# A change to a kernel

A Trainium2 kernel in raw Bass. Each change is traced through the code before it is run; then its result is given, and at the end why.

## The inputs

The reference program's inputs, by name, type and shape:

~~~text
L0_attn_x: float32 [16, 512, 128]
L0_attn_Wq: float32 [128, 128]
L0_attn_bq: float32 [128]
L0_attn_Wk: float32 [128, 128]
L0_attn_bk: float32 [128]
L0_attn_Wv: float32 [128, 128]
L0_attn_bv: float32 [128]
L0_attn_Wo: float32 [128, 128]
L0_attn_bo: float32 [128]
L0_ffn_shared_up: float32 [2, 64, 128]
L0_ffn_shared_down: float32 [2, 128, 64]
L0_ffn_routed_up: float32 [16, 64, 128]
L0_ffn_routed_down: float32 [16, 128, 64]
L0_ffn_router_w: float32 [16, 128]
L1_attn_qw: float16 [128, 128]
L1_attn_kw: float16 [128, 128]
L1_attn_vw: float16 [128, 128]
L1_attn_ow: float16 [128, 128]
L1_ffn_router_w: float32 [128, 8]
L1_ffn_router_b: float32 [8]
L1_ffn_w1: float32 [8, 128, 1024]
L1_ffn_w2: float32 [8, 512, 128]
~~~

## The kernel

This version passes the check below. Parts that the changes do not touch are left out, as marked.

~~~python
from contextlib import ExitStack
import numpy as np
import concourse.bass as bass
from concourse import mybir
ALU = mybir.AluOpType
ACT = mybir.ActivationFunctionType
F32 = mybir.dt.float32
F16 = mybir.dt.float16
BF16 = mybir.dt.bfloat16
I32 = mybir.dt.int32
U32 = mybir.dt.uint32
AX_X = mybir.AxisListType.X
P = 128
B, L, D = 16, 512, 128
NT = L // P
H, HD = 16, 8
G = H // 4
MROW = 4 * HD
NR0, TOPK, ED = 16, 4, 64
NC = 1 + NR0 * ED // P
KVW = 2 * D + 1 + NR0
E1, F1 = 8, 512
FC = F1 // P
CAP = B * L + P
NTILE = B * NT + E1
RING = 4
U = 4
LAG, AHEAD = 2, 4
NTAB = LAG + NTILE + AHEAD
EPS = 1e-5
EPS_Z = 1e-4
BIG = 256.0
NSENT = 4
K_ID, K_NEG, K_BD, K_TRI, K_ONE, K_SINB, K_COSB, K_RC, K_RS, K_W, K_SC, K_BH, K_E, K_J = range(14)
WIDTHS = [P, P, P, P, P, L, L, L, L, 1, 2 * NT, H, 3 * E1 + 1, NTAB]
KO = np.concatenate([[0], np.cumsum(WIDTHS)]).astype(int)
def constants():
    f = np.float32
    t = np.zeros((P, int(KO[-1])), f)
    def put(k, v):
        t[:, KO[k]:KO[k + 1]] = v
    i = np.arange(P)
    put(K_ID, np.eye(P))
    put(K_NEG, np.where(i[None, :] > i[:, None], -1e10, 0.0))
    put(K_BD, (i[:, None] // HD == i[None, :] // HD))
    put(K_BH, (i[:, None] // HD == np.arange(H)[None, :]))
    put(K_TRI, (i[:, None] < i[None, :]))
    put(K_ONE, 1.0)
    idx = (f(np.pi / 2) * np.arange(1, L + 1, dtype=f) / f(L)).astype(f)
    put(K_SINB, np.sin(idx).astype(f)[None, :])
    put(K_COSB, np.cos(idx).astype(f)[None, :])
    sc = np.stack([np.sin(idx).reshape(NT, P).T, np.cos(idx).reshape(NT, P).T], 1).astype(f)
    put(K_SC, sc.reshape(P, 2 * NT))
    inv = (f(1.0) / np.power(f(10000.0), np.arange(0, HD, 2, dtype=f) / f(HD))).astype(f)
    ang = (np.arange(L, dtype=f)[None, :] * inv[(i % HD) // 2][:, None]).astype(f)
    put(K_RC, np.cos(ang))
    put(K_RS, np.sin(ang) * np.where(i % 2 == 0, -1.0, 1.0)[:, None])
    put(K_W, np.where(i == MROW, BIG, np.where(i == MROW + 1, 1.0, 0.0))[:, None])
    put(K_E, np.concatenate([np.arange(E1) * CAP, E1 - np.arange(E1), np.arange(E1 + 1)])[None, :].astype(f))
    put(K_J, (np.arange(NTAB) - LAG)[None, :])
    return t
class Flow:
    def __init__(self, nc, plan):
        self.nc, self.plan, self.seen = nc, plan, {}
        self.base, self.n, self.sems, self.events = {}, {}, {}, {}
        self.loop, self.turn, self.turns = None, None, 1
    def sem(self, name, handle, credit):
        self.sems[name], self.base[name], self.n[name] = handle, credit, 0
        if credit:
            self.nc.sync.nop().then_inc(handle, credit)
    def mark(self, ins, name, sem, by=1):
        ins.then_inc(self.sems[sem], by)
        self.n[sem] += by
        self.events[name] = (sem, self.loop, self.base[sem] + self.n[sem])
        if self.loop:
            self.seen[(self.loop, name)] = (sem, self.n[sem])
    def same(self, name, other):
        self.events[name] = self.events[other]
        if self.loop:
            self.seen[(self.loop, name)] = self.seen[(self.loop, other)]
    def value(self, name):
        maybe, name = name.startswith("?"), name.lstrip("?")
        if self.loop:
            if name in self.events and self.events[name][1] == self.loop:
                return (*self.events[name][::2], True)
            if (self.loop, name) in self.plan:
                sem, k = self.plan[(self.loop, name)]
                return sem, self.base[sem] - self.plan[(self.loop, "total", sem)] + k, True
        if name not in self.events:
            assert not self.plan or maybe, name
            return None, 0, False
        return (*self.events[name][::2], False)
    def wait(self, eng, *names):
        most = {}
        for name in filter(None, names):
            sem, const, turns = self.value(name)
            if sem and (sem not in most or most[sem] < (turns, const)):
                most[sem] = turns, const
        for i, (sem, (turns, const)) in enumerate(most.items()):
            if i and eng is self.nc.sync:
                eng.sem_inc(self.junk, 1)
            step = self.plan.get((self.loop, "total", sem), 1)
            eng.wait_ge(self.sems[sem], self.turn * step + const if turns else const)
    def all(self, eng, *sems):
        for s in sems:
            eng.wait_ge(self.sems[s], self.base[s] + self.n[s])
    def enter(self, loop, turn, turns):
        for s in self.n:
            self.base[s] += self.n[s]
            self.n[s] = 0
        self.loop, self.turn, self.turns = loop, turn, turns
    def leave(self):
        for s in self.n:
            self.seen[(self.loop, "total", s)] = self.n[s]
            rest = (self.turns - 1) * self.n[s]
            self.events = {k: (es, None, v + rest) if es == s and lo == self.loop else (es, lo, v)
                           for k, (es, lo, v) in self.events.items()}
            self.base[s] += self.turns * self.n[s]
            self.n[s] = 0
        self.loop = None
def program(nc, io, plan):
    pe, act, dve, pool, sp = nc.tensor, nc.scalar, nc.vector, nc.gpsimd, nc.sync
    fl = Flow(nc, plan)
    ctx = ExitStack()
    with ctx:
        where = [ctx]
        def sb(name, shape, dt=F32):
            return where[-1].enter_context(nc.sbuf_tensor(name, shape, dt))
        def sem(name, credit=1024):
            fl.sem(name, ctx.enter_context(nc.semaphore("s_" + name)), credit)
        junk = ctx.enter_context(nc.semaphore("s_junk"))
# ... lines 132 to 137 left out
        for s in ("scatter", "gather0", "gather1"):
            sem(s, 0)
        def alone(eng):
            eng.sem_inc(junk, 1)
        M, W = fl.mark, fl.wait
        X = sb("X", [P, B * NT, D])
        kc = sb("kc", [P, int(KO[-1])])
        base = sb("base", [P, E1])
        slots = sb("slots", [P, B * NT])
        pmax = sb("pmax", [P, B * NT])
        zeros = sb("zeros", [P, D])
        def k(i):
            return kc[:, int(KO[i]):int(KO[i + 1])]
        ident = k(K_ID)
        even = sb("even", [P, 2, H, L], F16)
        w1 = even[:, :, :, :].rearrange("p s h l -> p (s h l)").bitcast(F32)
        share = sb("share", [P, (NC - 1) * L])
        w2 = share
        where.append(ctx.enter_context(ExitStack()))
        wq = sb("wq", [P, D])
        wkv = sb("wkv", [P, KVW])
# ... lines 159 to 173 left out
        oneb = sb("oneb", [P, P], BF16)
        neghalf = sb("neghalf", [P, NT])
        st = sb("st", [P, NT, 6])
        mv = sb("mv", [P, NT, 2])
# ... lines 178 to 193 left out
        sm = sb("sm", [P, 3, NT])
        e0 = sb("e0", [P, NT, NR0])
        px = sb("px", [P, NT, NR0 + NSENT])
        top = sb("top", [P, NT, 8])
        rest = sb("rest", [P, NT, NR0 + NSENT])
        gate = sb("gate", [P, NT, NR0])
        hid = sb("hid", [P, NC, L])
        yT = sb("yT", [P, L])
        gT = yT[0:NR0, :]
        xh, xl = parts[:, 0, :], parts[:, 1, :]
        rb = sb("rb", [P, L])
        qkh = sb("qkh", [P, 2, L], F16)
        qkl = sb("qkl", [P, 2, L], F16)
        lg1 = sb("lg1", [P, NT, E1])
        s1 = sb("s1", [P, 5, NT])
        e1 = sb("e1", [P, NT, E1])
        p1 = sb("p1", [P, NT, E1])
        oh = sb("oh", [P, NT, E1])
        ohb = sb("ohb", [P, NT, E1], BF16)
        rk = sb("rk", [P, NT, E1])
        slotu = sb("slotu", [P, NT], U32)
        qp = [even[:, 0], sb("qp1", [P, H, L], F16)]
        kp = [even[:, 1], sb("kp1", [P, H, L], F16)]
        vp = [sb(f"vp{i}", [P, NT, H, 2 * HD + 1], F16) for i in range(2)]
        nm = sb("nm", [P, 2, NT, 4])
        mt = sb("mt", [P, 2, NT, 2, 4], F16)
        mrow = sb("mrow", [8, 2, L], F16)
        pt = sb("pt", [P, RING, L])
        ph = sb("ph", [P, 4, L], F16)
        pl = sb("pl", [P, 4, L], F16)
        rsum = sb("rsum", [P, NT, 4])
        mlow = sb("mlow", [P, NT, 4, HD])
        merged = sb("merged", [P, NT, H, HD])
        mT = sb("mT", [P, L])
        PS = ctx.enter_context(nc.psum_tensor("PS", [P, 8, L], F32))
        S0, ST0, PV0, WK0 = 0, 2, 4, 6
        x_d = io["x"].rearrange("b (t p) d -> p b t d", p=P)
        out_d = io["out"].rearrange("b (t p) d -> p b t d", p=P)
        relay = {n: nc.dram_tensor("relay_" + n, [2, H, HD, L], F16, kind="Internal").ap() for n in "qk"}
        gate_d = nc.dram_tensor("gate_rows", [NR0, L], F32, kind="Internal").ap()
        xs_d = nc.dram_tensor("xs", [(E1 + 1) * CAP, D], F32, kind="Internal").ap()
        ys_d = nc.dram_tensor("ys", [(LAG + NTILE) * P, D], F32, kind="Internal").ap()
        M(sp.dma_start(X[:, 0:NT, :], x_d[:, 0]), "x", "in", 16)
        for i, (dst, src) in enumerate((
                (kc[:, :], io["consts"]), (wkv[:, :], io["wkv"]), (bkv[:, :], io["bkv"]), (wq[:, :], io["wq"]),
                (wo[:, :], io["wo"]), (cols[:, :], io["cols"]), (up[:, :], io["up"]), (down[:, :, :], io["down"]),
                (qk16[:, :], io["qk16"]), (v16[:, :], io["v16"]), (o16[:, :], io["o16"]), (rw1[:, :], io["rw1"]),
                (rb1[:, :], io["rb1"]))):
            M((act if i % 2 else sp).dma_start(dst, src), "weights", "w", 16)
        for e in (pe, act, dve, pool):
            W(e, "weights", "x")
        M(sp.dma_start(X[:, NT:, :], x_d[:, 1:].rearrange("p b t d -> p (b t) d")), "all x", "rest in", 16)
        act.copy(identb[:, :], ident)
        act.copy(identh[:, :], ident)
        act.copy(negb[:, :], k(K_NEG))
        act.copy(trib[:, :], k(K_TRI))
        act.copy(oneb[:, :], k(K_ONE))
        M(act.copy(wo1[:, :], o16[:, :]), "casts", "act")
        pool.memset(neghalf[:, :], -0.5)
        pool.memset(zeros[:, :], 0.0)
        pool.memset(px[:, :, NR0:], -1.0)
        M(pool.memset(vp[0][:, :, :, HD:HD + 1], 1.0), "fills", "pool")
        M(pool.memset(vp[1][:, :, :, HD:HD + 1], 1.0), "fills", "pool")
        M(dve.tensor_copy(base[:, :], kc[:, int(KO[K_E]):int(KO[K_E]) + E1]), "base", "dve")
        for i in range(2):
            for n, tile in (("q", qp[i]), ("k", kp[i])):
                M(dve.memset(tile[:, :, :].rearrange("p h l -> p (h l)").bitcast(F32), 0.0), f"{n} zero {i}", "dve")
            W(act, f"k zero {i}")
            M(act.copy(kp[i][MROW:MROW + 2, :, :].rearrange("p h l -> p (h l)"),
                       kc[MROW:MROW + 2, int(KO[K_W]):int(KO[K_W]) + 1].to_broadcast([2, H * L])), "k ones", "act")
        for e in (pe, act, dve, pool, sp):
            W(e, "casts", "fills", "base", "k ones", "q zero 1")
        ring = [0, "?none", "?none", None]
        def bank(hold=False):
            i = 1 - ring[3] if ring[3] is not None else ring[0]
            ring[0] = 1 - i
            if hold:
                ring[3] = i
            return i, ring[1 + i], PS[:, WK0 + i, :]
        def norm(n, xt, *free):
            alone(dve)
            for t in range(NT):
                m = dve.bn_stats(st[:, t, :], xt[:, t, :])
            M(m, n + "stats", "dve")
            W(dve, n + "stats")
            alone(dve)
            for t in range(NT):
                m = dve.bn_aggr(mv[:, t, :], st[:, t, :])
            M(m, n + "mean", "dve")
            W(pool, n + "mean")
            alone(pool)
            M(pool.tensor_scalar(ve[:, :], mv[:, :, 1], EPS, None, ALU.add), n + "var", "pool")
            W(pool, n + "var")
            M(pool.tensor_tensor(rstd[:, :], ve[:, :], neghalf[:, :], ALU.pow), n + "rstd", "pool")
            yield 3
            W(dve, n + "rstd", *free)
            for t in range(NT):
                m = dve.tensor_scalar(xn[:, t, :], xt[:, t, :], mv[:, t, 0:1], rstd[:, t:t + 1],
                                      ALU.subtract, ALU.mult)
            M(m, n + "xn", "dve")
            yield 2
        def softmax(n, src, width, ex, out):
            M(dve.tensor_reduce(sm[:, 0, :], src, AX_X, ALU.max), n + "mx", "dve")
            W(dve, n + "mx")
            M(dve.tensor_tensor(ex, src, sm[:, 0, :].unsqueeze(2).to_broadcast([P, NT, width]), ALU.subtract),
              n + "sub", "dve")
            W(act, n + "sub")
            M(act.activation(ex, ex, ACT.Exp), n + "exp", "act")
            yield 3
            W(dve, n + "exp")
            M(dve.tensor_reduce(sm[:, 1, :], ex, AX_X, ALU.add), n + "sum", "dve")
            W(dve, n + "sum")
            M(dve.reciprocal(sm[:, 2, :], sm[:, 1, :]), n + "rs", "dve")
            W(dve, n + "rs")
            M(dve.tensor_tensor(out, ex, sm[:, 2, :].unsqueeze(2).to_broadcast([P, NT, width]), ALU.mult),
              n + "p", "dve")
            W(dve, n + "p")
        def turn(n, src, free):
            i, used, ps = bank()
            W(pe, free, used)
            for t in range(NT):
                m = pe.transpose(ps[:, t * P:(t + 1) * P], src(t), ident)
            M(m, n, "pe")
            return i, ps
        def up_product(c):
            i, used, ps = bank()
            W(pe, used)
            M(pe.matmul(ps, up[:, c * P:(c + 1) * P], xnT[:, :], start=True, stop=True), f"up mm {c}", "pe")
            W(act, f"up mm {c}", "?downs")
            M(act.copy(hid[:, c, :], ps), f"up {c}", "act")
            ring[1 + i] = f"up {c}"
        def first_part(b):
            xt = X[:, bass.ds(b * NT, NT), :]
            yield from norm("0 ", xt, "?0 xnT mm", "?1 xnT mm", "?sorted")
            i, ps = turn("0 xnT mm", lambda t: xn[:, t, :], "0 xn")
            W(act, "0 xnT mm", "?logits mm")
            M(act.copy(xnT[:, :], ps), "0 xnT", "act")
            ring[1 + i] = "0 xnT"
            yield 1.5
            for t in range(NT):
# ... lines 334 to 337 left out
                W(dve, f"kvr mm {t}", "?gated all")
                M(dve.tensor_tensor(kvr[:, t, :], ps[:, 0:KVW], bkv[:, :], ALU.add), f"kvr {t}", "dve")
                ring[1 + i] = f"kvr {t}"
                W(dve, f"kvr {t}")
                for s in range(2):
                    m = dve.tensor_scalar(ks[:, t, s, :], kvr[:, t, 0:D], 0.0,
                                          k(K_SC)[:, s * NT + t:s * NT + t + 1], ALU.max, ALU.mult)
                M(m, f"k sin cos {t}", "dve")
                yield 0.6
# ... lines 347 to 350 left out
            M(pe.matmul(ps, wq[:, :], xnT[:, :], start=True, stop=True), "q mm", "pe")
            W(act, "q mm", "?q sin cos", "?low 1")
            M(act.activation(qT[:, :], ps, ACT.Relu, bias=cols[:, 0:1]), "q", "act")
            ring[1 + i] = "q"
            W(pool, "q")
            pool.tensor_tensor(qs[:, 0, :], qT[:, :], k(K_SINB), ALU.mult)
            M(pool.tensor_tensor(qs[:, 1, :], qT[:, :], k(K_COSB), ALU.mult), "q sin cos", "pool")
            yield 0.3
            up_product(4)
# ... lines 360 to 368 left out
            for s in range(2):
                dve.tensor_tensor(kvm[:, s, 0:D], ps[:, s * 256:s * 256 + D], k(K_BD), ALU.mult)
                m = dve.tensor_scalar(kvm[:, s, D:], k(K_BH), ps[:, s * 256 + D:s * 256 + D + 1], None, ALU.mult)
            M(m, "kv", "dve")
            ring[1 + i] = "kv"
            yield 1
            up_product(5)
            yield 1
            yield from softmax("r0 ", kvr[:, :, 2 * D + 1:], NR0, e0[:, :, :], px[:, :, 0:NR0])
            alone(dve)
            for t in range(NT):
                m = dve.max(top[:, t, :], px[:, t, 0:NR0])
            M(m, "top", "dve")
            W(dve, "top")
            M(dve.memset(top[:, :, TOPK:], -1.0), "top four", "dve")
            W(dve, "top four")
            alone(dve)
            for t in range(NT):
                m = dve.match_replace(rest[:, t, :], top[:, t, :], px[:, t, :], 0.0)
            M(m, "rest", "dve")
            W(dve, "rest", "?gT mm")
            M(dve.tensor_tensor(gate[:, :, :], px[:, :, 0:NR0], rest[:, :, 0:NR0], ALU.subtract), "gate", "dve")
            up_product(6)
            yield 2
# ... lines 393 to 434 left out
            yield 1
        def second_part(b, par):
            xt = X[:, bass.ds(b * NT, NT), :]
            W(sp, f"?scores {par}")
# ... lines 439 to 469 left out
            W(dve, "xh")
            M(dve.tensor_tensor(xl[:, :], ps, xh[:, :], ALU.subtract), "xl", "dve")
            ring[1 + i] = "xl"
            yield 2.5
# ... lines 474 to 479 left out
            M(dve.tensor_tensor(lg1[:, :, :], ps[:, 0:NT * E1].rearrange("p (t e) -> p t e", t=NT),
                                rb1[:, :].unsqueeze(1).to_broadcast([P, NT, E1]), ALU.add), "logits", "dve")
            ring[1 + i] = "logits"
            yield 1
            for n in range(2):
                got = []
                for s in range(2):
# ... lines 487 to 492 left out
                    got.append((i, ps))
                W(dve, f"qk mm {n}0", "?low 1", "?low 0")
                dve.tensor_tensor(ra[:, :], got[0][1], k(K_RC), ALU.mult)
                W(dve, f"qk mm {n}1")
                M(dve.tensor_tensor(rb[:, :], got[1][1], k(K_RS), ALU.mult), f"rope {n}", "dve")
                for i, _ in got:
                    ring[1 + i] = f"rope {n}"
                W(pool, f"rope {n}", "?high 1", "?high 0")
                M(pool.tensor_tensor(ra[:, :], ra[:, :], rb[:, :], ALU.add), "rotated", "pool")
                yield 2.5
                W(act, "rotated", "?relay out k", "?relay out q")
                M(act.copy(qkh[:, n, :], ra[:, :]), f"high {n}", "act")
                W(dve, f"high {n}", "?relay out k", "?relay out q")
                M(dve.tensor_tensor(qkl[:, n, :], ra[:, :], qkh[:, n, :], ALU.subtract), f"low {n}", "dve")
                W(sp, f"low {n}", "?relayed in")
                for c, src in enumerate((qkh, qkl)):
                    M(sp.dma_start(relay["qk"[n]][c], src[:, n, :]), "relay out " + "qk"[n], "relay " + "qk"[n], 16)
                yield 1
            for n, name in enumerate("qk"):
                W(sp, f"relay out {name}")
                for c in range(4):
                    src = relay[name][(c // 2, c % 2)[n]].rearrange("h d l -> d h l")
                    M(sp.dma_start((qp, kp)[n][par][c * HD:(c + 1) * HD, :, :], src), "relayed in", "relay in", 16)
            i, used, ps = bank()
            W(pe, "xl", used)
# ... lines 518 to 523 left out
            v = ps.rearrange("p (t h d) -> p t h d", t=NT, h=H)
            M(act.copy(vp[par][:, :, :, 0:HD], v), "v high", "act")
            W(dve, "v high", f"?pv {par}")
            M(dve.tensor_tensor(vp[par][:, :, :, HD + 1:], v, vp[par][:, :, :, 0:HD], ALU.subtract), f"v {par}", "dve")
            ring[1 + i] = f"v {par}"
            yield 1
# ... lines 530 to 533 left out
            W(dve, "p max")
            desc = kc[:, int(KO[K_E]) + E1:int(KO[K_E]) + 2 * E1].unsqueeze(1).to_broadcast([P, NT, E1])
            M(dve.tensor_tensor(rk[:, :, :], p1[:, :, :], s1[:, 3, :].unsqueeze(2).to_broadcast([P, NT, E1]),
                                ALU.is_equal), "is max", "dve")
            W(dve, "is max")
            M(dve.tensor_tensor(rk[:, :, :], rk[:, :, :], desc, ALU.mult), "order", "dve")
            W(dve, "order")
            M(dve.tensor_reduce(s1[:, 4, :], rk[:, :, :], AX_X, ALU.max), "first", "dve")
            W(dve, "first", "?ranks mm")
            first = s1[:, 4, :].unsqueeze(2).to_broadcast([P, NT, E1])
            dve.tensor_tensor(ohb[:, :, :], first, desc, ALU.is_equal)
            M(dve.tensor_tensor(oh[:, :, :], first, desc, ALU.is_equal), "one hot", "dve")
# ... lines 546 to 556 left out
            M(dve.tensor_tensor(rk[:, :, :], ps[:, 0:NT * E1].rearrange("p (t e) -> p t e", t=NT),
                                base[:, :].unsqueeze(1).to_broadcast([P, NT, E1]), ALU.add), "rows", "dve")
            W(dve, "rows")
            M(dve.tensor_tensor(base[:, :], base[:, :], ps[:, NT * E1:(NT + 1) * E1], ALU.add), "base", "dve")
            ring[1 + i] = "base"
            M(dve.tensor_tensor(rk[:, :, :], rk[:, :, :], oh[:, :, :], ALU.mult), "row of its", "dve")
            W(dve, "row of its")
            sl = slots[:, bass.ds(b * NT, NT)]
            M(dve.tensor_reduce(s1[:, 2, :], rk[:, :, :], AX_X, ALU.add), "slot", "dve")
            W(dve, "slot", "?sorted")
            dve.tensor_copy(sl, s1[:, 2, :])
            M(dve.tensor_copy(slotu[:, :], s1[:, 2, :]), "slots", "dve")
            W(pool, "slots")
            alone(pool)
            for t in range(NT):
                M(pool.indirect_dma_start(xs_d, bass.IndirectOffsetOnAxis(ap=slotu[:, t:t + 1], axis=0),
                                          xn[:, t, :], None), "sorted", "scatter", 16)
                yield 1
        S_UNITS = [((0, 1, 2, 3), 0), ((0, 1), 1), ((2, 3), 1)] + [((j,), t) for t in (2, 3) for j in range(4)]
        sring = [0]
        VW = 2 * HD + 1
        HIGH_ON_POOL = ()
        LOW_ON_POOL = ()
        def max_unit(par, g, n):
            heads, qt = S_UNITS[n]
            N = (qt + 1) * P
            i = sring[0]
            sring[0] ^= 1
            ps = PS[:, S0 + i, :]
            W(pe, f"?max bank {i}", n == 0 and "relayed in", n == 0 and "cleared")
            for m, j in enumerate(heads):
                pe.matmul(ps[:, m * N:(m + 1) * N], qp[par][:, 4 * g + j, qt * P:(qt + 1) * P],
                          kp[par][:, 4 * g + j, 0:N], start=(m == 0), stop=False, skip_group_check=True)
            nh = len(heads)
            sc = ps[:, 0:nh * N].rearrange("p (j c) -> p j c", j=nh)
            m = pe.matmul(sc[:, :, qt * P:], identb[:, :], negb[:, :].unsqueeze(1).to_broadcast([P, nh, P]),
                          start=False, stop=True, skip_group_check=True)
            M(m, f"max mm {n}", "pe")
            W(dve, f"max mm {n}")
            M(dve.tensor_reduce(nm[:, g % 2, qt, heads[0]:heads[0] + nh], sc, AX_X, ALU.max, negate=True),
              f"max bank {i}", "dve")
        def max_parts(g):
            W(dve, f"?m mm {g % 2}", "max bank 0", "max bank 1")
            M(dve.tensor_scalar(mt[:, g % 2, :, 0, :], nm[:, g % 2, :, :], 1.0 / BIG, None, ALU.mult), "m high", "dve")
            W(dve, "m high")
            M(dve.scalar_tensor_tensor(out=mt[:, g % 2, :, 1, :], in0=mt[:, g % 2, :, 0, :], scalar=-BIG,
                                       in1=nm[:, g % 2, :, :], op0=ALU.mult, op1=ALU.add), "m low", "dve")
        def max_rows(par, g):
            i, used, ps = bank()
            ps = ps.bitcast(F16)
            W(pe, "m low", used)
            alone(pe)
            for t in range(NT):
                m = pe.transpose(ps[0:8, t * P:(t + 1) * P], mt[:, g % 2, t, :, :].rearrange("p a b -> p (a b)"),
                                 identh[:, :])
            M(m, f"m mm {g % 2}", "pe")
            W(act, f"m mm {g % 2}", f"?m in {g % 2}")
            M(act.copy(mrow[:, g % 2, :], ps[0:8, 0:L]), "m row", "act")
            ring[1 + i] = "m row"
            W(act, "m row")
            for c in range(2):
                M(act.dma_start(qp[par][MROW + c:MROW + c + 1, 4 * g:4 * g + 4, :], mrow[4 * c:4 * c + 4, g % 2, :]),
                  f"m in {g % 2}", f"m{g % 2}", 16)
        PAIR = [[(0, 0, 0)], [(0, 1, 0), (0, 3, 384)], [(1, 0, 0)], [(1, 1, 0), (1, 3, 384)], [(0, 2, 0), (1, 2, 256)]]
        NS = 5 * H // 2
        def score_slot(par, u):
            g = u // 10
            i = u % 2
            ps = PS[:, ST0 + i, :]
            W(pe, f"?exp {(u - 2) % 4}", u % 10 == 0 and f"m in {g % 2}")
            for j, kt, o in PAIR[u % 5]:
                h = u // 5 * 2 + j
                pe.matmul(ps[:, o:o + L - kt * P], kp[par][:, h, kt * P:(kt + 1) * P], qp[par][:, h, kt * P:],
                          start=(o == 0), stop=False, skip_group_check=True)
            step = PAIR[u % 5][-1][2]
            d = ps.rearrange("p (a c) -> p a c", c=P)
            d = d[:, 0:step // P + 1:step // P, :] if step else d[:, 0:1, :]
            n = 2 if step else 1
            m = pe.matmul(d, negb[:, :], identb[:, :].unsqueeze(1).to_broadcast([P, n, P]),
                          start=False, stop=True, skip_group_check=True)
            M(m, "st mm" if u < NS - 1 else f"scores {par}", "pe")
            W(act, "st mm" if u < NS - 1 else f"scores {par}", f"?p low {(u - RING) % 4}", f"?pv slot {u % 4}")
            m = act.activation(pt[:, u % RING, :], ps, ACT.Exp, scale=1.0 / SCALE)
            if u in HIGH_ON_POOL:
                M(m, f"exp {u % 4}", "act")
                W(pool, f"exp {u % 4}", f"?pv slot {u % 4}")
                M(pool.tensor_copy(ph[:, u % 4, :], pt[:, u % RING, :]), f"p high {u % 4}", "pool")
            else:
                M(act.activation(ph[:, u % 4, :], ps, ACT.Exp, scale=1.0 / SCALE), f"exp {u % 4}", "act")
                fl.same(f"p high {u % 4}", f"exp {u % 4}")
            e, n = (pool, "pool") if u in LOW_ON_POOL else (dve, "dve")
            W(e, f"p high {u % 4}", f"?pv slot {u % 4}")
            M(e.tensor_tensor(pl[:, u % 4, :], pt[:, u % RING, :], ph[:, u % 4, :], ALU.subtract), f"p low {u % 4}", n)
        def value_slot(par, u):
            g = u // 10
            W(pe, f"p low {u % 4}", u == 0 and f"v {par}", u % 10 == 0 and f"?heads {g % 2}")
            for j, kt, o in PAIR[u % 5]:
                h = u // 5 * 2 + j
                for qt in range(kt, NT):
                    at = (qt * 4 + h % 4) * VW
                    c = o + (qt - kt) * P
                    pe.matmul(PS[:, PV0 + g % 2, at:at + VW], ph[:, u % 4, c:c + P], vp[par][:, kt, h, :],
                              start=(u % 10 == 0 and qt == 0), stop=False, skip_group_check=True)
                    m = pe.matmul(PS[:, PV0 + g % 2, at:at + VW], pl[:, u % 4, c:c + P], vp[par][:, kt, h, :],
                                  start=False, stop=(kt == qt), skip_group_check=True)
            M(m, f"pv slot {u % 4}", "pe")
            if u == NS - 1:
                fl.same(f"pv {par}", f"pv slot {u % 4}")
        def heads_out(g):
            o = PS[:, PV0 + g % 2, 0:16 * VW].rearrange("p (t j c) -> p t j c", t=NT, j=4)
            W(dve, f"pv slot {(10 * g + 9) % 4}", f"?heads {(g + 1) % 2}", g == 0 and "?mT mm")
            M(dve.reciprocal(rsum[:, :, :], o[:, :, :, HD]), "r sum", "dve")
            W(dve, "r sum")
            r = rsum[:, :, :].unsqueeze(3).to_broadcast([P, NT, 4, HD])
            m = merged[:, :, 4 * g:4 * g + 4, :]
            dve.tensor_tensor(mlow[:, :, :, :], o[:, :, :, HD + 1:], r, ALU.mult)
            M(dve.tensor_tensor(m, o[:, :, :, 0:HD], r, ALU.mult), "products", "dve")
            W(dve, "products")
            M(dve.tensor_tensor(m, m, mlow[:, :, :, :], ALU.add), f"heads {g % 2}", "dve")
        burst, BURST = [], 10
        UNITS, PARTS, ROWS = (1, 1), 6, 7
        TAIL = 1
        VLAG = 3
        def attention(b, par, following):
            xt = X[:, bass.ds(b * NT, NT), :]
            nxt = []
            for u in range(NS + VLAG):
                if VLAG <= u < NS:
                    score_slot(par, u)
                if u >= NS and following is not None:
                    score_slot(following, u - NS)
                if u % 10 == 0 and u < NS - 10:
                    nxt = [(par, u // 10 + 1, n) for n in range(len(S_UNITS))]
                if u == NS - 11 and following is not None:
                    nxt = [(following, 0, n) for n in range(len(S_UNITS))]
                for a in nxt[:UNITS[0]]:
# ... lines 693 to 695 left out
                if u >= VLAG:
                    value_slot(par, u - VLAG)
                n = UNITS[1] + (burst.pop() if burst else 0)
                for a in nxt[:n]:
                    max_unit(*a)
# ... lines 701 to 703 left out
                if u < NS - 10 and u % 10 == ROWS:
                    max_rows(par, u // 10 + 1)
                if u == NS - 11 + PARTS and following is not None:
                    max_parts(0)
                if u == NS - 11 + ROWS and following is not None:
                    max_rows(following, 0)
                if u >= VLAG and (u - VLAG) % 10 == 9:
                    heads_out((u - VLAG) // 10)
                yield
            for _ in range(TAIL):
                yield
            i, ps = turn("mT mm", lambda t: merged[:, t, :, :].rearrange("p h d -> p (h d)"), f"heads {(G - 1) % 2}")
            W(act, "mT mm", "?out mm")
            M(act.copy(mT[:, :], ps), "mT", "act")
            ring[1 + i] = "mT"
            yield
            i, used, ps = bank()
            W(pe, "mT", used)
            for t in range(NT):
                m = pe.matmul(ps[:, t * P:(t + 1) * P], mT[:, t * P:(t + 1) * P], wo1[:, :], start=True, stop=True)
            M(m, "out mm", "pe")
            W(dve, "out mm")
            M(dve.tensor_tensor(xt, xt, ps.rearrange("p (t d) -> p t d", t=NT), ALU.add), "x2", "dve")
            ring[1 + i] = "x2"
            yield
        def together(main, *sides):
            sides = [[gen, total, lo, hi, 0] for gen, total, lo, hi in sides if gen]
            at = 0
            for _ in main:
                at += 0.5
                for s in sides:
                    gen, total, lo, hi, done = s
                    while s[0] and s[4] * (hi - lo) < (at - lo) * total:
                        got = next(gen, None)
                        if got is None:
                            s[0] = None
                        else:
                            s[4] += got
            for s in sides:
                s[4] += sum(s[0] or ())
                assert abs(s[1] - s[4]) < 0.1, s[4]
        def attend(b, par, more=2):
            together(attention(b, par, 1 - par if more else None),
                     (second_part(b + 1, 1 - par) if more else None, WAIT2, FIRST2, CUT),
                     (first_part(b + 2) if more == 2 else None, WAIT1, CUT, LAST))
        WAIT1, WAIT2, CUT = 23.7, 47.4, 22
        LAST, FIRST2 = NS + VLAG + 1, 0
        for part in first_part(0), second_part(0, 0):
            for _ in part:
                pass
        W(dve, "all x")
        for _ in first_part(1):
            pass
        for n in range(len(S_UNITS)):
            max_unit(0, 0, n)
        max_parts(0)
        max_rows(0, 0)
        for u in range(VLAG):
            score_slot(0, u)
        engines = ("pe", "act", "dve", "pool")
        dmas = ("rest in", "gate out", "gate in", "relay q", "relay k", "relay in", "clear", "m0", "m1", "scatter")
        for e in (pe, act, dve, pool, sp):
            fl.all(e, *engines, *dmas)
            alone(e)
        with nc.Fori(0, B // 2 - 1) as it:
            fl.enter("batches", it, B // 2 - 1)
            ring[:] = fl.plan.get("ring", ring)
            ring[0] = 0
            for par in range(2):
                attend(it * 2 + par, par)
            fl.seen["ring"] = list(ring)
            fl.leave()
        attend(B - 2, 0, 1)
        W(sp, "scores 0")
        M(sp.dma_start(w1, io["w1"]), "w1", "w1", 16)
        W(sp, "gated all", "q sin cos", "attn", "attn mm", "gate")
        M(sp.dma_start(w2[:, :], io["w2"]), "w1", "w1", 16)
        attend(B - 1, 1, 0)
        for e in (pe, act, dve, pool, sp):
            fl.all(e, *engines, *dmas)
            alone(e)
        where.pop().close()
        where.append(ctx.enter_context(ExitStack()))
        ti = sb("ti", [P, 4, E1 + 1], I32)
        tf = sb("tf", [P, 6, E1 + 1])
        yrow = sb("yrow", [P, B * NT])
        ystep = sb("ystep", [P, B * NT])
        ja = sb("ja", [P, E1 + 1, NTAB])
        jb = sb("jb", [P, E1 + 1, NTAB])
        jr = sb("jr", [P, 4, NTAB])
        ji = sb("ji", [P, 3, NTAB], I32)
        xsb = sb("xsb", [P, U, D])
        xsT = sb("xsT", [P, 2, P])
# ... lines 797 to 800 left out
        E = kc[:, int(KO[K_E]):int(KO[K_E]) + E1]
        idx9 = kc[:, int(KO[K_E]) + 2 * E1:int(KO[K_E + 1])]
        step = [0]
        def D_(ins):
            step[0] += 1
            M(ins, f"chain {step[0]}", "dve")
            W(dve, f"chain {step[0]}")
        M(dve.tensor_copy(ti[:, 0, 0:E1], base[:, :]), "zero rows", "dve")
        D_(dve.tensor_tensor(tf[:, 0, 0:E1], base[:, :], E, ALU.subtract))
        D_(dve.tensor_scalar(tf[:, 0, 0:E1], tf[:, 0, 0:E1], float(P - 1), None, ALU.add))
        D_(dve.tensor_copy(ti[:, 1, 0:E1], tf[:, 0, 0:E1]))
        D_(dve.tensor_scalar(ti[:, 2, 0:E1], ti[:, 1, 0:E1], 7, None, ALU.arith_shift_right))
        D_(dve.tensor_copy(tf[:, 1, 0:E1], ti[:, 2, 0:E1]))
        D_(dve.memset(tf[:, 2, 0:1], 0.0))
        for e in range(E1):
            D_(dve.tensor_tensor(tf[:, 2, e + 1:e + 2], tf[:, 2, e:e + 1], tf[:, 1, e:e + 1], ALU.add))
        D_(dve.memset(tf[:, 3, :], 1e9))
        D_(dve.tensor_copy(tf[:, 3, 0:E1], tf[:, 2, 1:E1 + 1]))
        jj = k(K_J).unsqueeze(1).to_broadcast([P, E1 + 1, NTAB])
        def over_j(v):
            return v.unsqueeze(2).to_broadcast([P, E1 + 1, NTAB])
        D_(dve.tensor_tensor(ja[:, :, :], jj, over_j(tf[:, 2, :]), ALU.is_ge))
        D_(dve.tensor_tensor(jb[:, :, :], jj, over_j(tf[:, 3, :]), ALU.is_lt))
        D_(dve.tensor_tensor(ja[:, :, :], ja[:, :, :], jb[:, :, :], ALU.mult))
        by_j = ja[:, :, :].rearrange("p e j -> p j e")
        D_(dve.tensor_tensor(jb[:, :, :], ja[:, :, :], over_j(idx9), ALU.mult))
        D_(dve.tensor_reduce(jr[:, 0, :], jb[:, :, :].rearrange("p e j -> p j e"), AX_X, ALU.add))
        D_(dve.tensor_tensor(jb[:, :, :], ja[:, :, :], over_j(tf[:, 2, :]), ALU.mult))
        D_(dve.tensor_reduce(jr[:, 1, :], jb[:, :, :].rearrange("p e j -> p j e"), AX_X, ALU.add))
        D_(dve.tensor_tensor(jr[:, 1, :], k(K_J), jr[:, 1, :], ALU.subtract))
        D_(dve.tensor_scalar(jr[:, 1, :], jr[:, 1, :], float(P), None, ALU.mult))
        D_(dve.scalar_tensor_tensor(out=jr[:, 2, :], in0=jr[:, 0, :], scalar=float(CAP), in1=jr[:, 1, :],
                                    op0=ALU.mult, op1=ALU.add))
        D_(dve.tensor_scalar(jr[:, 3, :], jr[:, 2, :], float(E1 * CAP), None, ALU.min))
        D_(dve.tensor_scalar(jr[:, 0, :], jr[:, 0, :], float(E1 - 1), float(2 * F1), ALU.min, ALU.mult))
        D_(dve.tensor_copy(ji[:, 0, :], jr[:, 0, :]))
        D_(dve.tensor_scalar(ji[:, 1, :], ji[:, 0, :], 1, None, ALU.arith_shift_right))
        D_(dve.tensor_copy(ji[:, 2, :], jr[:, 3, :]))
        M(dve.memset(act1[:, :, :], 0.0), "tables", "dve")
        D_(dve.tensor_scalar(tf[:, 4, 0:E1], tf[:, 2, 0:E1], float(P), None, ALU.mult))
        D_(dve.tensor_tensor(tf[:, 4, 0:E1], tf[:, 4, 0:E1], E, ALU.subtract))
        D_(dve.tensor_scalar(yrow[:, :], slots[:, :], float(LAG * P), None, ALU.add))
        for e in range(1, E1):
            D_(dve.tensor_tensor(tf[:, 5, 0:1], tf[:, 4, e:e + 1], tf[:, 4, e - 1:e], ALU.subtract))
            D_(dve.tensor_scalar(ystep[:, :], slots[:, :], float(e * CAP), tf[:, 5, 0:1], ALU.is_ge, ALU.mult))
            D_(dve.tensor_tensor(yrow[:, :], yrow[:, :], ystep[:, :], ALU.add))
        M(pool.memset(aT[:, :, :], 0.0), "no aT", "pool")
        W(sp, "zero rows")
        for e in range(E1):
            row = sp.value_load(ti[0:1, 0, e:e + 1], min_val=0, max_val=E1 * CAP - P)
            M(sp.dma_start(xs_d[bass.ds(row, P), :], zeros[:, :]), "pad", "pad", 16)
        M(sp.dma_start(xs_d[E1 * CAP:E1 * CAP + P, :], zeros[:, :]), "pad", "pad", 16)
        W(sp, "pad", "tables")
        W(pe, "tables", "w1", "no aT")
        W(act, "tables", "no aT")
        HB, TB, XB, YB = 0, 4, 5, 6
        def load(u, col):
            W(sp, f"?xsT mm {u}")
            row = sp.value_load(ji[0:1, 2, bass.ds(col, 1)], min_val=0, max_val=E1 * CAP)
            M(sp.dma_start(xsb[:, u, :], xs_d[bass.ds(row, P), :]), f"xs in {u}", f"xs{u}", 16)
        def tile_turned(u):
            W(pe, f"xs in {u}", f"?xsT {(u - 1) % U}")
            M(pe.transpose(PS[:, XB, 0:P], xsb[:, u, :], ident), f"xsT mm {u}", "pe")
            W(act, f"xsT mm {u}", f"?h mm {(u - 2) % U}")
            M(act.copy(xsT[:, u % 2, :], PS[:, XB, 0:P]), f"xsT {u}", "act")
        def hidden(u, off):
            W(pe, f"?xsT {u}", f"?glu {(u - 2) % U}")
            for i in range(2):
                m = pe.matmul(PS[:, HB + 2 * (u % 2) + i, :], xsT[:, u % 2, :], w1[:, bass.ds(off + i * F1, F1)],
                              start=True, stop=True)
            M(m, f"h mm {u}", "pe")
            W(act, f"h mm {u}", f"?glu {(u - 2) % U}")
            M(act.activation(sil[:, u % 2, :], PS[:, HB + 2 * (u % 2), :], ACT.Silu), f"silu {u}", "act")
            W(dve, f"silu {u}", f"?aT mm {(u - 2) % U}")
            M(dve.tensor_tensor(act1[:, u % 2, :], sil[:, u % 2, :], PS[:, HB + 2 * (u % 2) + 1, :], ALU.mult),
              f"glu {u}", "dve")
        def hidden_turned(u):
            W(pe, f"?glu {u}", f"?aT {(u - 1) % U}")
            for c in range(FC):
                m = pe.transpose(PS[:, TB, c * P:(c + 1) * P], act1[:, u % 2, c * P:(c + 1) * P], ident)
            M(m, f"aT mm {u}", "pe")
            W(dve, f"aT mm {u}", f"?y mm {(u - 2) % U}")
            M(dve.tensor_copy(aT[:, u % 2, :], PS[:, TB, :]), f"aT {u}", "dve")
        def outputs(u, off, row):
            W(pe, f"?aT {u}", f"?y copy {(u - 2) % U}")
            for c in range(FC):
                m = pe.matmul(PS[:, YB + u % 2, 0:D], aT[:, u % 2, c * P:(c + 1) * P],
                              w2[:, bass.ds(off + c * D, D)], start=(c == 0), stop=(c == FC - 1))
            M(m, f"y mm {u}", "pe")
            W(act, f"y mm {u}", f"?ys out {u}")
            M(act.copy(ysb[:, u, :], PS[:, YB + u % 2, 0:D]), f"y copy {u}", "act")
            W(sp, f"y copy {u}")
            M(sp.dma_start(ys_d[bass.ds(row, P), :], ysb[:, u, :]), f"ys out {u}", f"ys{u}", 16)
        def offset(col, of):
            return pe.value_load(ji[0:1, of, bass.ds(col, 1)], min_val=0, max_val=(E1 - 1) * (2 * F1, FC * D)[of])
# ... lines 896 to 942 left out
SCALE = float(np.sqrt(np.float16(D)))
_INS = [("x", (B, L, D), "float32"), ("consts", (P, int(KO[-1])), "float32"), ("wkv", (P, KVW), "float32"),
# ... lines 945 to 949 left out
def build(nc, plan):
    io = {n: nc.dram_tensor("in_" + n, list(s), mybir.dt.from_np(np.dtype(d)), kind="ExternalInput").ap()
          for n, s, d in _INS}
    io["out"] = nc.dram_tensor("out_y", [B, L, D], F32, kind="ExternalOutput").ap()
    return program(nc, io, plan)
# ... lines 955 to 973 left out
def kernel(**inputs):
    import concourse.bacc as _bacc
    from concourse.bass_utils import run_bass_kernel_spmd as _run
    plan = build(_bacc.Bacc("TRN2", target_bir_lowering=False, num_devices=1), {})
    nc = _bacc.Bacc("TRN2", target_bir_lowering=False, num_devices=1)
    assert build(nc, plan) == plan
    arrays = {"in_" + n: np.ascontiguousarray(v) for n, v in layouts({n: np.asarray(v) for n, v in inputs.items()}).items()}
    r = _run(nc, [arrays], core_ids=[0])
    return r.results[0]["out_y"]
~~~

## The check

Each version is built for the chip and then run in the instruction-level simulator with its race detector on. The run must end, and the outputs must be finite and agree with the reference within bounds. A version can fail by a data race, a semaphore race, a deadlock, NaN or inf, wrong values, a read of memory that it has not written, or a refusal by the build. The simulator fills memory that was never written with NaN and refuses most reads of bytes that still belong to an earlier tile.

## Change 1, to the kernel above

~~~diff
--- before.py
+++ after.py
@@ -31,8 +31,8 @@
 EPS_Z = 1e-4
 BIG = 256.0
 NSENT = 4
-K_ID, K_NEG, K_BD, K_TRI, K_ONE, K_SINB, K_COSB, K_RC, K_RS, K_W, K_SC, K_BH, K_E, K_J = range(14)
-WIDTHS = [P, P, P, P, P, L, L, L, L, 1, 2 * NT, H, 3 * E1 + 1, NTAB]
+K_ID, K_NEG, K_BD, K_TRI, K_ONE, K_SINB, K_COSB, K_RC, K_RS, K_SC, K_BH, K_E, K_J = range(13)
+WIDTHS = [P, P, P, P, P, L, L, L, L, 2 * NT, H, 3 * E1 + 1, NTAB]
 KO = np.concatenate([[0], np.cumsum(WIDTHS)]).astype(int)
 def constants():
     f = np.float32
@@ -55,7 +55,6 @@
     ang = (np.arange(L, dtype=f)[None, :] * inv[(i % HD) // 2][:, None]).astype(f)
     put(K_RC, np.cos(ang))
     put(K_RS, np.sin(ang) * np.where(i % 2 == 0, -1.0, 1.0)[:, None])
-    put(K_W, np.where(i == MROW, BIG, np.where(i == MROW + 1, 1.0, 0.0))[:, None])
     put(K_E, np.concatenate([np.arange(E1) * CAP, E1 - np.arange(E1), np.arange(E1 + 1)])[None, :].astype(f))
     put(K_J, (np.arange(NTAB) - LAG)[None, :])
     return t
@@ -240,29 +239,28 @@
                 (qk16[:, :], io["qk16"]), (v16[:, :], io["v16"]), (o16[:, :], io["o16"]), (rw1[:, :], io["rw1"]),
                 (rb1[:, :], io["rb1"]))):
             M((act if i % 2 else sp).dma_start(dst, src), "weights", "w", 16)
-        for e in (pe, act, dve, pool):
-            W(e, "weights", "x")
         M(sp.dma_start(X[:, NT:, :], x_d[:, 1:].rearrange("p b t d -> p (b t) d")), "all x", "rest in", 16)
+        pool.memset(neghalf[:, :], -0.5)
+        pool.memset(zeros[:, :], 0.0)
+        pool.memset(px[:, :, NR0:], -1.0)
+        pool.memset(vp[0][:, :, :, HD:HD + 1], 1.0)
+        M(pool.memset(vp[1][:, :, :, HD:HD + 1], 1.0), "fills", "pool")
+        for i in range(2):
+            for tile in kp[i], qp[i]:
+                M(dve.memset(tile[:, :, :].rearrange("p h l -> p (h l)").bitcast(F32), 0.0),
+                  "zeros" if tile is kp[i] else "zero queries", "dve")
+            W(pool, "zeros", f"ones {i - 1}" if i else "fills")
+            M(pool.memset(kp[i][MROW:MROW + 2, :, :], BIG), f"ones {i}", "pool")
+        for e in (pe, act):
+            W(e, "weights")
         act.copy(identb[:, :], ident)
         act.copy(identh[:, :], ident)
         act.copy(negb[:, :], k(K_NEG))
         act.copy(trib[:, :], k(K_TRI))
         act.copy(oneb[:, :], k(K_ONE))
         M(act.copy(wo1[:, :], o16[:, :]), "casts", "act")
-        pool.memset(neghalf[:, :], -0.5)
-        pool.memset(zeros[:, :], 0.0)
-        pool.memset(px[:, :, NR0:], -1.0)
-        M(pool.memset(vp[0][:, :, :, HD:HD + 1], 1.0), "fills", "pool")
-        M(pool.memset(vp[1][:, :, :, HD:HD + 1], 1.0), "fills", "pool")
-        M(dve.tensor_copy(base[:, :], kc[:, int(KO[K_E]):int(KO[K_E]) + E1]), "base", "dve")
-        for i in range(2):
-            for n, tile in (("q", qp[i]), ("k", kp[i])):
-                M(dve.memset(tile[:, :, :].rearrange("p h l -> p (h l)").bitcast(F32), 0.0), f"{n} zero {i}", "dve")
-            W(act, f"k zero {i}")
-            M(act.copy(kp[i][MROW:MROW + 2, :, :].rearrange("p h l -> p (h l)"),
-                       kc[MROW:MROW + 2, int(KO[K_W]):int(KO[K_W]) + 1].to_broadcast([2, H * L])), "k ones", "act")
-        for e in (pe, act, dve, pool, sp):
-            W(e, "casts", "fills", "base", "k ones", "q zero 1")
+        W(pe, "casts")
+        W(dve, "x", "fills")
         ring = [0, "?none", "?none", None]
         def bank(hold=False):
             i = 1 - ring[3] if ring[3] is not None else ring[0]
@@ -599,8 +597,8 @@
             W(dve, f"?m mm {g % 2}", "max bank 0", "max bank 1")
             M(dve.tensor_scalar(mt[:, g % 2, :, 0, :], nm[:, g % 2, :, :], 1.0 / BIG, None, ALU.mult), "m high", "dve")
             W(dve, "m high")
-            M(dve.scalar_tensor_tensor(out=mt[:, g % 2, :, 1, :], in0=mt[:, g % 2, :, 0, :], scalar=-BIG,
-                                       in1=nm[:, g % 2, :, :], op0=ALU.mult, op1=ALU.add), "m low", "dve")
+            M(dve.scalar_tensor_tensor(out=mt[:, g % 2, :, 1, :], in0=nm[:, g % 2, :, :], scalar=1.0 / BIG,
+                                       in1=mt[:, g % 2, :, 0, :], op0=ALU.mult, op1=ALU.subtract), "m low", "dve")
         def max_rows(par, g):
             i, used, ps = bank()
             ps = ps.bitcast(F16)
@@ -748,9 +746,16 @@
                      (first_part(b + 2) if more == 2 else None, WAIT1, CUT, LAST))
         WAIT1, WAIT2, CUT = 23.7, 47.4, 22
         LAST, FIRST2 = NS + VLAG + 1, 0
-        for part in first_part(0), second_part(0, 0):
-            for _ in part:
-                pass
+        part = first_part(0)
+        next(part)
+        W(dve, "weights", "fills")
+        W(pool, "weights")
+        M(dve.tensor_copy(base[:, :], kc[:, int(KO[K_E]):int(KO[K_E]) + E1]), "base", "dve")
+        for _ in part:
+            pass
+        W(sp, "ones 1", "zero queries")
+        for _ in second_part(0, 0):
+            pass
         W(dve, "all x")
         for _ in first_part(1):
             pass
~~~

### Trace

1. The hunks, in order.
- Constants: `K_W` and its width-1 column leave `WIDTHS`; later offsets in `KO` move down by 1.
- `constants()`: `put(K_W, ...)` goes.
- Prologue: the wait of pe, act, dve and pool on "weights", "x" goes. The Pool memsets move up; only the last is marked "fills". VectorE zeroes `kp[i]` ("zeros"), then `qp[i]` ("zero queries"). Pool memsets `kp[i][32:34]` to `BIG` ("ones i"). pe and act wait on "weights".
- The closing five-engine wait becomes `W(pe, "casts")` and `W(dve, "x", "fills")`; the "base" copy leaves.
- `max_parts`: "m low" becomes `nm / BIG - mt[..., 0, :]`.
- Driver: after the first `next(part)`, dve waits on "weights", "fills", pool on "weights", then the "base" copy; `W(sp, "ones 1", "zero queries")` precedes `second_part(0, 0)`.

2. Constant table. `kc`, `K_SC`, `K_E` and `K_J` all index through `KO`, and the input shape is `int(KO[-1])`, now 2791 columns. Both uses of `K_W` are deleted. `layouts` is left out.

3. Arithmetic. Before, key rows 32 and 33 held 256 and 1, giving 256·hi + (nm − 256·hi) = nm. Now both rows hold 256 and lo = nm/256 − hi, giving 256·hi + 256·lo = nm. Does float16 lose lo? With nm = 40, hi is about 0.156, its rounding error at most 6.1e-5, near the smallest normal float16. The subnormal step 6e-8 times 256 gives 1.5e-5 in the shift. The shift is common to one query's row of scores and `heads_out` divides by `rsum`, so even a lost lo cancels. The values survive.

4. Semaphore values, relative to the credit. `pool`: "fills" +1, "ones 0" +2, "ones 1" +3, "0 var" +4, "0 rstd" +5. `dve`: "zeros" +1, "zero queries" +2, "zeros" +3, "zero queries" +4, "0 stats" +5, "0 mean" +6, "base" +7, "0 xn" +8. `mark` overwrites the name, so trip 0's `W(pool, "zeros", "fills")` waits dve +1 and pool +1, and trip 1 waits dve +3 and pool +2. Each Pool memset follows the zeroing of its own `kp[i]`. No wait names a later increment, so no cycle forms here.

5. The new Pool memset is in SBUF, starts at partition 32, covers 2 partitions and 16 × 512 float16 elements; 256.0 is exact. The old ScalarE copy wrote the same slice. The Trainium skill does not say that GpSimd refuses this form, so a refusal is a small open risk.

6. Does one mark cover five Pool fills? The Trainium skill (GPSIMD Engine Reference) states that each core serves its partitions of every instruction in turn, and that completion needs all eight cores. So "fills" implies the four earlier memsets. `neghalf`, read by the `pow` in `norm`, is covered by Pool's own wait on "fills" in trip 0. `px[:, :, NR0:]` and `vp` reach VectorE through `W(dve, "x", "fills")`.

7. Readers of the weights. `bn_stats` reads `X[:, 0:4]` after the wait on "x". Pool's "0 var" and "0 rstd" read `mv`, `ve` and `neghalf`, no DMA data. The generator stops at `yield 3`, the waits on "weights" (13 × 16 = 208) are placed, and only then come `bkv`, `k(K_SC)`, `k(K_SINB)` and the "base" copy. TensorE waits on "weights" and "casts"; ScalarE on "weights". VectorE lost its wait on "casts", but its printed lines name none of the cast tiles. `base` is next read at "rows", behind `W(dve, "0 rstd")`, many waits on later dve values such as "kvr 0", and so after dve +7.

8. Zeroed tiles against the relay. The DMAs "relayed in" write rows 0–31 of `qp[0]`, `kp[0]` from sp, behind `W(sp, "ones 1", "zero queries")`, which is pool +3 and dve +4 and covers all four tiles. The two-semaphore wait on sp uses `self.junk`, whose assignment falls in left-out lines. TensorE first reads the tiles in `max_unit` after "relayed in", a DMA issued behind that wait, so rows 32–33 and the zero rows are ordered through the chain. The DMA "m in" from act follows "m row", "m mm", "m low", far behind dve +4. Parity 1 is used after the `fl.all` barrier. Lines 439–469, after `W(sp, f"?scores {par}")`, are left out; "cleared" presumably belongs there, and they also follow the new sp wait.

9. What did the removed wait on "casts" order for ScalarE itself? Old code: `W(e, "casts", ...)` included act, and "k ones" came later still. New code: act waits on "weights" only, then issues six copies. These write `identb`, `identh`, `negb`, `trib`, `oneb`, `wo1`, six names. Its next instruction is `act.copy(xnT, ps)` after "0 xnT mm". That transpose sits on pe behind `W(pe, "casts")`, so every later ScalarE instruction follows the casts by way of pe. VectorE joins the chain at `W(dve, "kvr mm 0")`, Pool at `W(pool, "q")`. Before those points VectorE writes `st`, `mv`, `base`, `xn` and Pool writes `ve`, `rstd`.

10. Do early writes meet DMAs in flight? The memsets now run during the weight loads. `qp[0]`, `kp[0]` are views of `even`, shared only with `w1`, loaded after the batch loop. `qp1`, `kp1`, `vp`, `px`, `neghalf`, `zeros`, `st`, `mv` are separate allocations and no target of the weight loads. `share` is untouched by these writes. The allocations of `xn`, `ve`, `rstd` and the cast tiles except `oneb` are left out; `xn` is written after the dve wait on "weights".

11. SyncE lost its wait on "casts", "fills", "base". Its `first_part` DMAs (gate rows) are left out and must wait on VectorE results, all later than +7. `zeros`, written by Pool, is read by the printed pad DMAs after `fl.all`; any read in the clear of step 8 follows "ones 1", which implies "fills".

12. Names in the loop. The removed names "q zero i", "k zero i", "k ones" have no printed user left. "base" is marked again in `second_part`. The placement of waits next to each other changes: `W(pe, "weights")`, `W(pe, "casts")`, then `W(pe, "0 xn")`, and `W(dve, "weights", "fills")` before one copy. The Trainium skill does not say how many waits may precede one instruction; the old prologue stacked five semaphores' worth without `alone`, and the new stacks are shorter.

13. Weighing. Every removed wait has a replacement or a chain on the printed lines, and the new split reproduces the shift. The riskiest new access is Pool's memset of `kp[i][MROW:MROW + 2]`, between VectorE's zeroing and TensorE's first read; `W(pool, "zeros", ...)` closes the first side and `W(sp, "ones 1", "zero queries")` with "relayed in" the second. Residual risks, in order: an unordered access in left-out lines, then a refusal of that memset. The forecast is a pass.

Verdict before the run: it passes the check (chance of passing: 77 in 100).

### Result

The version failed with a data race.

~~~text
RaceCondition: Serialization hazard (Pool instruction with Q7 core 0 writing SBUF partitions 32-47 then Pool instruction with Q7 core 2 writing SBUF partitions 32-47): the earlier instruction is Pool instruction #11 and engine Pool is only synchronized with Pool instructions through #10 when the current instruction issues; two Q7 cores both reading, or both writing, the same 16 SBUF partitions at the same time can corrupt data and hang the Pool engine (seen on trn2 hardware). Make the Pool engine wait for the earlier instruction's completion before it issues the current one.
Earlier instruction:
I-104 :  PL Memset wait:S[s_pool]>=1026 out=[dt.float16@kp1_set+262144:[[8192, 2], [1, 8192]]] mode=Const constant=23552  update:S[s_pool]++1
Current instruction:
I-129 :  PL TensorScalarPtr out=[dt.float32@ve_set:[[4, 128], [1, 4]]] in=[dt.float32@mv_set+1:[[8, 128], [2, 4]], 0.00001] op0=AluOpType.add reverse0=False op1=AluOpType.bypass reverse1=False apply_transpose=False is_tensor_scalar_addr=False is_scalar_tensor_tensor=False is_tensor_tensor_scan=False negate_second_output=False  update:S[s_pool]++1
~~~

## Trying a fix

The message pairs Pool instruction #11, I-104, the `BIG` memset of `kp[1]`, with I-129, the `EPS` tensor_scalar into `ve`. Cores are counted from the operand's start partition: the memset starts at 32, so core 0 writes partitions 32-47. `ve` starts at 0, so core 2 writes them. I-104 itself waits for s_pool 1026, "ones 0", hence completion through #10. Before "0 var", Pool waits only on "0 mean", a VectorE event that implies nothing about "ones 1". The change's partition-32 Pool memset set this off; the old ScalarE copy used no Q7 core. A repair can make Pool wait for "ones 1", s_pool 1027, before its next compute instruction. Waiting directly after the loop serves every later one. "fills" and "ones 0" already guard the two earlier changes of start.

~~~diff
--- before.py
+++ after.py
@@ -252,4 +252,5 @@
             W(pool, "zeros", f"ones {i - 1}" if i else "fills")
             M(pool.memset(kp[i][MROW:MROW + 2, :, :], BIG), f"ones {i}", "pool")
+        W(pool, "ones 1")
         for e in (pe, act):
             W(e, "weights")
~~~

Pool issues `ve` only after s_pool reaches 1027, so both partition-32 memsets are complete before core 2 can touch partitions 32-47. The wait adds no increment, and its target needs only VectorE's zeroing, which does not wait on Pool, so no cycle forms. One more wait stands before `alone(pool)`, fewer than the old prologue stacked. The remaining risk is a second fault later in the run, likely in left-out lines that relied on the removed prologue waits. A pass is likely. Chance of passing: 83 in 100.

The patched version passed the check.

The run confirms that the wait closes the reported pair and that no second fault follows; the patched version was not run on a chip. It cures the fault and keeps the whole change, giving up only the overlap of the last memset with "0 var". No other printed place needs it. "the two earlier changes of start" is false: both `kp` memsets start at partition 32, so only "fills" guards one. "needs only VectorE's zeroing" omits Pool's own "fills" and "ones 0". The forecast's left-out lines were a guess.

## Why change 1 failed

The rule comes from the check's message: two Q7 cores may not both read, or both write, the same 16 partitions unordered, even in different tensors. Before the change ScalarE wrote those rows, and no printed Pool instruction started at a partition other than 0. The message reports corruption and hangs on trn2 hardware; the Trainium skill (GPSIMD Engine Reference) agrees that consecutive Pool instructions are no barrier between cores.

The trace in hindsight. Step 5 checked only legality: the memset "starts at partition 32, covers 2 partitions". Step 13 assumed that only accesses to the same bytes need ordering, and looked for an unordered access only in left-out lines, while both instructions of this pair are printed. Step 4 listed "ones 1" +3 and "0 var" +4 side by side without asking what orders them.

The printed code held a clue: `W(pool, "zeros", f"ones {i - 1}" if i else "fills")` makes Pool wait on itself before each such memset, and in the failing version no such wait followed the last one. The patched version adds it. Step 6 cited the GPSIMD page but passed over its warning.

One other slip: step 2's 2791 columns should be 640 + 2048 + 8 + 16 + 25 + 78 = 2815. The trace named no second fault, and the run showed none.

To carry over. Where two Pool compute instructions make different Q7 cores read, or different Q7 cores write, the same 16 partitions, even in different tensors, check that Pool waits for the earlier one's completion before it issues the later one. The cores are counted from each operand's start partition, so a new instruction with another start, as this memset at partition 32, needs the check against the Pool instructions before it and after it; between operands with the same start the same core serves the same partitions.
